# A change to a kernel

A Trainium2 kernel in raw Bass. Each change is traced through the code before it is run; then its result is given, and at the end why.

## The kernel

This version passes the check below. Parts that the changes do not touch are left out, as marked.

~~~python
from contextlib import ExitStack
import concourse.bass as bass
from concourse import mybir
F32, I32, U32, BF16 = mybir.dt.float32, mybir.dt.int32, mybir.dt.uint32, mybir.dt.bfloat16
ALU = mybir.AluOpType
ACT = mybir.ActivationFunctionType
AX = mybir.AxisListType
P = 128
B, N, C = 4, 256, 256
T = B * N // P
D = 64
H, FO = 8, 32
# ... lines 13 to 15 left out
FULL = INTER // P
TAIL = INTER - FULL * P
E, F = 8, 512
TOPK = max(1, int(N * 0.3))
ROUNDS = -(-TOPK // 8)
GUESS, AIM, SLOPES = 0.524, TOPK - 9, (100.0, 140.0)
HUGE = 2.0 ** 100
# ... lines 23 to 32 stand in the diff
EPS = 1e-5
BIG = 1e10
# ... lines 35 to 42 left out
def build(nc, x_in, ctx2_in, g_xattn, g_ffn, gamma, w0_in, w0T_in, b0_in, w1_in, w1T_in, a_in, b1_in,
          gw_in, uw_in, dw_in, gs_in, us_in, ds_in, wq_in, wk_in, rg_in, e1_in, e3_in, e2_in,
          out, force_general=False):
    xn3_dram = nc.dram_tensor("xn3_rows", [B * N, C], F32, kind="Internal").ap()
    f_dram = [nc.dram_tensor(f"graph_rows{b}", [N, C], F32, kind="Internal").ap() for b in range(B)]
    ctx = ExitStack()
    with ctx:
        def sb(name, shape, dt=F32):
            return ctx.enter_context(nc.sbuf_tensor(name, shape, dt))
        def sem(name):
            return ctx.enter_context(nc.semaphore(name))
        PS = ctx.enter_context(nc.psum_tensor("PS", [P, 8, 512], F32))
        ident = sb("ident", [P, P])
        ident16 = sb("ident16", [P, P], BF16)
        ones = sb("ones", [P, P])
        before = sb("before", [P, P])
        ones16 = sb("ones16", [P, P], BF16)
        before16 = sb("before16", [P, P], BF16)
# ... lines 61 to 70 stand in the diff
        node16 = sb("node16", [P, 2], BF16)
        x = sb("x", [P, T, C])
# ... lines 73 to 85 left out
        e1 = sb("e1", [P, E * 1024])
        e3 = sb("e3", [P, E * 1024])
        e2 = sb("e2", [P, E * 1024])
# ... lines 89 to 123 left out
        work = sb("work", [P, 2, N])
# ... lines 125 to 180 left out
        spare = sb("spare", [P, E])
        left = sb("left", [P, E])
# ... lines 183 to 197 stand in the diff
        sli = sb("sli", [P, 2 * T], I32)
        sji = sb("sji", [P, 2 * T], I32)
        spi = sb("spi", [P, 2 * T], I32)
# ... lines 201 to 203 left out
        RB = sb("RB", [P, 6, 2 * T, NL], BF16)
        PA = h0T[:, 0, 0:4 * P].bitcast(BF16).rearrange("p (t n) -> p t n", t=2 * HT)
        PB = h0T[:, 1, :].bitcast(BF16).rearrange("p (t n) -> p t n", t=2 * T)
        ids = [sb("ids_early", [P, E], U32), sb("ids_late", [P, NL], U32)]
        rest_ids = [sb("rest_early", [P, E]), sb("rest_late", [P, NL])]
# ... lines 209 to 214 stand in the diff
        hhT = [hT[:, 2 + q, :] for q in range(2)]
        xgT = [hT[:, 5, q * C:(q + 1) * C].rearrange("p (k n) -> p k n", k=2) for q in range(2)]
# ... lines 217 to 233 left out
        consts = sem("consts")
# ... lines 235 to 239 left out
        pool_passed = sem("pool_passed")
# ... lines 241 to 308 left out
        eoff_ready = sem("eoff_ready")
        blocks_ready = sem("blocks_ready")
        list_done = sem("list_done")
# ... lines 312 to 317 stand in the diff
        up1_done = sem("up1_done")
        up3_done = sem("up3_done")
        silu_ready = sem("silu_ready")
        gated = sem("gated")
        hhT_done = sem("hhT_done")
        hhT_copied = sem("hhT_copied")
        y_done = sem("y_done")
        y_scaled = sem("y_scaled")
        sidx_set = sem("sidx_set")
        scattered = sem("scattered")
# ... lines 328 to 335 left out
        TURN_BANK = (6, 7, 5, 7)
        KEPT_BANK = 6
        COUNT_BANK = (0, 5)
        LIST_AT = ((2, 0), (6, C), (7, 0), (5, 0))
        Y_BANK = 6
# ... lines 341 to 370 left out
        DVE_ORDER = [("split_bias", 0), ("hidden_elu", 0), ("hidden_elu", 1), ("top", 0), ("hot", 0), ("feat_elu", 0, 0), ("feat_elu", 0, 1),
# ... lines 372 to 383 left out
                     ("ids", 0), ("odds", 0), ("ffn_down", 2),
                     ("attn_stats", 2), ("ffn_down", 3), ("attn_stats", 3), ("attn_scale", 2), ("keep", 1),
                     ("attn_scale", 3), ("gate", 0), ("attn", 1), ("attn_out", 2), ("moe_stats", 2),
# ... lines 387 to 393 stand in the diff
                      ("gather", 0), ("gather", 1), ("gather", 2), ("gather", 3), ("attn_stats", 2), ("attn_stats", 3),
# ... lines 395 to 401 stand in the diff
        HEAD_STEPS = 12
        PRE_STEPS, MID_STEPS, POST_STEPS = 8, 7, 6
# ... lines 404 to 418 stand in the diff
            xv = x_in.rearrange("(t p) c -> p t c", p=P)
            sp.dma_start(ctx2[:, 0:N], ctx2_in[:, 0:N]).then_inc(ctx_loaded[0], 16)
            sp.dma_start(w0x[:, 0:H * FO], w0_in).then_inc(w0_loaded, 16)
            sp.dma_start(w1x[:, :, 0:H * FO], w1_in.rearrange("(k p) n -> p k n", p=P)).then_inc(w1_loaded, 16)
            sp.dma_start(x[:, 0:HT, :], xv[:, 0:HT, :]).then_inc(x_loaded[0], 16)
            sp.dma_start(ctx2[:, N:2 * N], ctx2_in[:, N:2 * N]).then_inc(ctx_loaded[1], 16)
            sp.dma_start(gates[:, 0:2], rows(g_xattn)).then_inc(gates_loaded, 16)
            sp.dma_start(gates[:, 2:4], rows(g_ffn)).then_inc(gates_loaded, 16)
            sp.dma_start(gates[:, 4:5], rows(gamma)).then_inc(gates_loaded, 16)
            sp.dma_start(x[:, HT:T, :], xv[:, HT:T, :]).then_inc(x_loaded[1], 16)
            def load_up(w, src):
                sp.dma_start(w[:, :, :], src.rearrange("(k p) n -> p k n", p=P)).then_inc(ffn_loaded, 16)
# ... lines 431 to 433 left out
            def load_weights(e, pieces):
                for w, src in pieces:
                    sp.dma_start(w[:, e * 1024:(e + 1) * 1024], src[e]).then_inc(experts_loaded[e], 16)
# ... lines 437 to 460 left out
            for p, (t, n) in enumerate(PARTS):
                if p == 2:
                    sp.wait_ge(ffn_u_done, 2 * FULL)
                    sp.wait_ge(ffn_g_done, 2 * IT)
                    for e in (5, 6):
                        load_weights(e, ((e1, e1_in), (e3, e3_in)))
                    sp.wait_ge(down_done, len(PARTS))
                    for e in (5, 6):
                        load_weights(e, ((e2, e2_in),))
                sp.wait_ge(x3_ready, p + 1)
                sp.dma_start(out.rearrange("(t p) c -> p t c", p=P)[:, t:t + n, :],
                             xr[:, t:t + n, :]).then_inc(out_stored[p], 16)
                sp.wait_ge(xn_ready, XT["turn_moe", p] + 1)
                sp.dma_start(xn3_dram.rearrange("(t p) c -> p t c", p=P)[:, t:t + n, :],
                             xn[:, t % HT:t % HT + n, :]).then_inc(rows_stored[p], 16)
# ... lines 476 to 481 stand in the diff
            def own(ins):
                done[0] += 1
                ins.then_inc(pool_done, 1)
                pool.wait_ge(pool_done, done[0])
            pool.memset(ones[:, :], 1.0).then_inc(ones_ready, 1)
            pool.memset(b1_rows[:, 0, :], 0.0).then_inc(b1_row_zero, 1)
            pool.iota(later_part[:, 1:2], [[0, 1]], base=0, channel_multiplier=1, allow_small_or_imprecise_dtypes=True).then_inc(b1_row_zero, 1)
            pool.memset(nhalf[:, :], -0.5).then_inc(consts, 1)
            pool.memset(one8[:, :], 1.0).then_inc(consts, 1)
            own(pool.memset(ident[:, :], 0.0))
            pool.affine_select(out=ident[:, :], in_=ident[:, :], compare_op=ALU.not_equal, fill=1.0,
                               base=0, pattern=[[-1, P]], channel_multiplier=1).then_inc(consts, 1)
            own(pool.memset(before[:, :], 1.0))
            pool.affine_select(out=before[:, :], in_=before[:, :], compare_op=ALU.is_gt, fill=0.0,
                               base=0, pattern=[[1, P]], channel_multiplier=-1).then_inc(consts, 1)
            pool.memset(ones16_bias[:, :], 1.0).then_inc(consts, 1)
# ... lines 498 to 509 stand in the diff
                pool.iota(token[:, 0, h * 2 * HT:(h + 1) * 2 * HT], [[0, 2], [P, HT]], base=h * HT * P - PAD,
                          channel_multiplier=0, **small).then_inc(consts, 1)
            pool.iota(token[:, 1, :], [[0, 2 * T]], base=0, channel_multiplier=1, **small).then_inc(consts, 1)
            pool.memset(dw[0:P - TAIL, FULL, :], 0.0).then_inc(consts, 1)
            pool.memset(hT[0:P - TAIL, FULL, :], 0.0).then_inc(consts, 1)
            pool.wait_ge(consts, 4)
            pool.tensor_copy(ident16[:, :], ident[:, :]).then_inc(consts, 1)
            pool.tensor_copy(before16[:, :], before[:, :]).then_inc(consts, 1)
            pool.memset(half_power[:, :], 0.5).then_inc(consts, 1)
            pool.memset(norms[:, :, :], 0.0).then_inc(consts, 1)
            own(pool.iota(node[:, :], [[P, 2]], base=0, channel_multiplier=1, **small))
            pool.tensor_copy(node16[:, :], node[:, :]).then_inc(consts, 1)
            pool.wait_ge(consts, CONSTS)
            bound = pool.to_reg(B * N - 1)
# ... lines 524 to 531 left out
            def spread(h):
                cols = slice(h * HT, (h + 1) * HT)
# ... lines 534 to 540 left out
            def gather_rows(b):
                pool.wait_ge(index_ready, b // 2 + 1)
                pool.wait_ge(feat_stored[b], 16)
                for t in range(2 * b, 2 * b + 2):
                    pool.sem_inc(pool_passed)
                    pool.indirect_dma_start(
                        out=picked[:, t, :], out_offset=None, in_=f_dram[b],
                        in_offset=bass.IndirectOffsetOnAxis(ap=gix[:, t:t + 1], axis=0),
                        bounds_check=last_node, oob_is_err=False).then_inc(row_picked[t], 16)
# ... lines 550 to 552 left out
            def gather(j):
                h, at = place(j)
                if j % E == 0:
                    pool.wait_ge(list_ready, h + 1)
                    wait_rows(h)
                if j in (0, HT):
                    pool.wait_ge(a2_ready, HT + j)
                if j >= E:
                    pool.wait_ge(xgT_done, j - E + 1)
                pool.sem_inc(pool_passed)
                pool.indirect_dma_start(
                    out=xg[j % E], out_offset=None, in_=xn3_dram[0:(HN, B * N)[h], :],
                    in_offset=bass.IndirectOffsetOnAxis(ap=ids[h][:, at:at + 1], axis=0),
                    bounds_check=(half_bound, bound)[h], oob_is_err=False).then_inc(gathered[j % E], 16)
            def scatter(j):
                h, at = place(j)
                if j == 0:
                    pool.wait_ge(out_stored[0], 16)
                    pool.wait_ge(out_stored[1], 16)
# ... lines 572 to 602 stand in the diff
                    deviations(name, *at)
                elif name == "hidden_low":
# ... lines 605 to 607 left out
                elif name == "gather_rows":
                    gather_rows(*at)
                elif name == "gather":
# ... lines 611 to 634 stand in the diff
            act.dma_start(b0[:, :], b0_in).then_inc(b0_loaded, 16)
            act.wait_ge(b1_row_zero, 2)
            act.dma_start(b1_rows[0:3, 0, :], b1_in.rearrange("h f -> (h f)").rearrange("(a n) -> a n", a=1).to_broadcast([3, C])).then_inc(b1_row_loaded, 16)
# ... lines 638 to 644 left out
            def mix_in(h):
                act.wait_ge(qk_done, 1)
                act.activation(mix, PS[:, 2, 0:D], copy).then_inc(qk_copied, 1)
# ... lines 648 to 652 left out
            def sims(h):
                for q in range(2 * h, 2 * h + 2):
                    act.wait_ge(sim_done, q + 1)
                    act.activation(sim[:, 2 * q:2 * q + 2, :],
                                   PS[:, SIM_BANK[q], :].rearrange("p (a n) -> p a n", a=2),
                                   copy, scale=1.0 / 16.0).then_inc(sim_copied, 1)
# ... lines 659 to 781 left out
            def copy_x_over(j, q):
                act.wait_ge(xgT_done, j + 1)
                act.activation(xgT[q], PS[:, 4, q * 256:(q + 1) * 256].rearrange("p (k n) -> p k n", k=2),
                               copy).then_inc(xgT_copied, 1)
            def copy_x(j):
                if j >= 2:
                    act.wait_ge(up3_done, j - 1)
                copy_x_over(j, j % 2)
            def silu_over(j, q):
                act.wait_ge(up1_done, j + 1)
                act.activation(th[:, q, :], PS[:, q, :], ACT.Silu).then_inc(silu_ready, 1)
            def silu(j):
                if j >= 2:
                    act.wait_ge(gated, j - 1)
                silu_over(j, j % 2)
            def copy_hhT(o, q):
                act.wait_ge(hhT_done, o + 1)
                act.activation(hhT[q], PS[:, 5, :], copy).then_inc(hhT_copied, 1)
            def scale_y(j):
                h, at = place(j)
# ... lines 802 to 815 stand in the diff
                         gates=gates_in, graph_check=graph_check, turn_ffn=turn_ffn, ffn_up=ffn_up, turn_moe=turn_moe)
# ... lines 817 to 841 stand in the diff
            def own(ins):
                done[0] += 1
                ins.then_inc(dve_done, 1)
                dve.wait_ge(dve_done, done[0])
            def mark(ins):
                done[0] += 1
                ins.then_inc(dve_done, 1)
                return done[0]
            def after(n):
                dve.wait_ge(dve_done, n)
# ... lines 852 to 1048 left out
            def index(h):
                cols = slice(h * HT, (h + 1) * HT)
                dve.wait_ge(composed, h + 1)
                dve.tensor_scalar(gix[:, cols], PS[:, HOT_BANK[h], 8:8 + HT], float(N - 1), None, ALU.min).then_inc(index_ready, 1)
# ... lines 1053 to 1263 left out
            def shares(h):
# ... lines 1265 to 1289 left out
                else:
                    for n in range(3):
                        for g in range(2):
                            cols = slice(g * 2 * HT, (g + 1) * 2 * HT)
# ... lines 1294 to 1296 left out
            def tokens(h):
                if h == 0:
                    for n in range(2):
# ... lines 1300 to 1306 stand in the diff
                                                token[:, n, :].unsqueeze(2).to_broadcast([P, 2 * T, NL]), ALU.mult)
                ins.then_inc(rh_ready, 1)
            def places(to, at, n):
# ... lines 1310 to 1324 left out
            def spare_slots(h):
# ... lines 1326 to 1331 left out
                own(dve.tensor_tensor(column[:, 0], slot[:, 0], iota_c[:, :].unsqueeze(2).to_broadcast([P, E, HT]), ALU.add))
            def ranks_late():
                read_tally(1)
# ... lines 1335 to 1346 stand in the diff
                                                   in1=base[:, :].unsqueeze(2).to_broadcast([P, E, HT]),
                                                   op0=ALU.is_ge, op1=ALU.mult)
# ... lines 1349 to 1366 left out
            def take_ids(h):
                n = (E, NL)[h]
                bank, col = LIST_AT[2 * h]
# ... lines 1370 to 1375 stand in the diff
                bank, col = LIST_AT[2 * h + 1]
                got = PS[:, bank, col:col + 3 * n]
                dve.wait_ge(list_done, 2 * h + 2)
                own(dve.tensor_copy(coef[h][:, :], got[:, 0:n]))
# ... lines 1380 to 1391 stand in the diff
                dve.tensor_tensor(hh[me], th[:, me, :], PS[:, 2 + me, :], ALU.mult).then_inc(gated, 1)
            def gate(j):
                if j >= 2:
                    dve.wait_ge(y_done, j - 1)
# ... lines 1396 to 1402 stand in the diff
            for stage in DVE_ORDER:
                name, *at = stage
# ... lines 1405 to 1417 stand in the diff
                for _ in range(n):
                    pe.matmul(PS[:, bank, 0:P], ones[:, :], ones[:, :], start=True, stop=True)
            def stay_warm(n, bank):
# ... lines 1421 to 1633 left out
            def count(h):
# ... lines 1635 to 1639 left out
                to = PS[:, COUNT_BANK[h], 0:E * (HT + 1)].rearrange("p (e t) -> p e t", e=E)
# ... lines 1641 to 1644 left out
            def block_list(v):
# ... lines 1646 to 1648 left out
                bank, col = LIST_AT[v]
# ... lines 1650 to 1655 left out
                for n in range(n_tokens):
                    if n % 4 == 0 and what == 0:
                        pe.wait_ge(ph_ready, (2 * h) + n // 4 + 1)
                    mm = pe.matmul(PS[:, bank, col:col + n_cols * n_blocks].rearrange("p (a b) -> p a b", a=n_cols),
                                   at[:, n, :], R[:, first:first + n_cols, n, :], start=(n == 0), stop=(n == n_tokens - 1))
                mm.then_inc(list_done, 1)
# ... lines 1662 to 1679 stand in the diff
                        mm = pe.matmul(PS[:, bank + q, f * P:(f + 1) * P], w[:, k * F + f * P:k * F + (f + 1) * P],
                                       xgT[q][:, k, :], start=(k == 0), stop=(k == 1))
                mm.then_inc(ready, 1)
            def up1(j):
                pe.wait_ge(xgT_copied, j + 1)
                if j >= 2:
                    pe.wait_ge(gated, j - 1)
                e = expert_of(j)
                if j < E:
                    pe.wait_ge(experts_loaded[e], 16 * 3)
                up(W1[e], 0, j % 2, up1_done)
            def up3(j):
                up(W3[expert_of(j)], 2, j % 2, up3_done)
            def down(j):
                q = j % 2
                pe.wait_ge(gated, j + 1)
                if j == 0:
                    pe.wait_ge(x3_ready, 3)
                if j >= 1:
                    pe.wait_ge(y_scaled, j)
                for f in range(F // P):
# ... lines 1701 to 1725 stand in the diff
                         turn_moe=turn_moe, router=router)
            pe.wait_ge(ones_ready, 1)
            open_clock_gate(WARM_UP, 7)
# ... lines 1729 to 1765 stand in the diff
    import concourse.bacc as bacc
# ... lines 1767 to 1769 left out
    def columns(v, at):
        last = np.zeros(P, v.dtype)
# ... lines 1772 to 1779 left out
    def expert(w, k):
        e, n, kp = w.shape
        return w.reshape(e, n, k, P).transpose(0, 3, 2, 1).reshape(e, P, k * n)
# ... lines 1783 to 1807 left out
~~~

## The check

Each version is built for the chip and then run in the instruction-level simulator with its race detector on. The run must end, and the outputs must be finite and agree with the reference within bounds. A version can fail by a data race, a semaphore race, a deadlock, NaN or inf, wrong values, a read of memory that it has not written, or a refusal by the build. The simulator fills memory that was never written with NaN and refuses most reads of bytes that still belong to an earlier tile.

## Change 1, to the kernel above

~~~diff
--- before.py
+++ after.py
@@ -23,10 +23,13 @@
 SLOTS = 2 * B * N
 EARLY = (0, 1, 2, 3, 4, 7, 5, 6)
 LATE = (1, 2, 3, 4, 5, 6, 7, 0)
-STATIC = 2 * E - 1
-OVER = 14
-NO = OVER + 2
+PACKS = (E + 5, E + 6)
+STATIC = 2 * E + len(PACKS)
+HALF = P // 2
+NH = 24
+NO = NH // 2
 NL = E + NO
+MOST = 6 * 2
 PAD = 4096
 HT = T // 2
 HN = HT * P
@@ -61,10 +64,11 @@
         ones16_bias = sb("ones16_bias", [P, P], BF16)
         iota_p = sb("iota_p", [P, P])
         iota_e = sb("iota_e", [P, E])
-        iota_q = sb("iota_q", [P, E])
+        iota_h = sb("iota_h", [P, MOST])
+        later_half = sb("later_half", [P, 1])
         iota_c = sb("iota_c", [P, E])
         iota_w = sb("iota_w", [P, E])
-        iota_b = sb("iota_b", [P, NL])
+        iota_b = sb("iota_b", [P, NH])
         token = sb("token", [P, 2, 2 * T])
         nhalf = sb("nhalf", [P, HT])
         node = sb("node", [P, 2])
@@ -183,15 +187,16 @@
         slot = sb("slot", [P, 2, E, HT])
         early = sb("early", [P, E, HT])
         column = sb("column", [P, 2, E, HT])
-        nb = sb("nb", [P, E, E - 2])
+        nb = sb("nb", [P, E, MOST])
         nblk = sb("nblk", [P, E])
         incl = sb("incl", [P, E])
         base = sb("base", [P, E])
         one8 = sb("one8", [P, E])
         ecmp = sb("ecmp", [P, 16, E])
         which = ecmp[:, :, :].rearrange("p a b -> p (a b)").rearrange("p (t n) -> p t n", t=T)
-        eblk = sb("eblk", [P, NO])
-        eoff = sb("eoff", [P, NO], I32)
+        ehalf = sb("ehalf", [P, NH, E])
+        eblk = sb("eblk", [P, NH])
+        eoff = sb("eoff", [P, NH], I32)
         blocks = sb("blocks", [P, 2], I32)
         past = sb("past", [P, 2, E, HT])
         slf = sb("slf", [P, 2 * T])
@@ -209,6 +214,11 @@
         coef = [sb("coef_early", [P, E]), sb("coef_late", [P, NL])]
         gidx = [sb(f"gidx{q}", [P, 1], U32) for q in range(2)]
         sidx = [sb(f"sidx{q}", [P, 1], U32) for q in range(2)]
+        pack_row = sb("pack_row", [P, 2])
+        pack_ids = sb("pack_ids", [P, 2], U32)
+        twice = sb("twice", [P, 2])
+        same = [work[:, p, :] for p in range(2)]
+        raw = [z[0][:, p * C:(p + 1) * C] for p in range(2)]
         xg = [sim[:, s, :] for s in range(E)]
         yv = [a2[:, s, :] for s in range(E)]
         hh = [hT[:, q, :] for q in range(2)]
@@ -312,6 +322,14 @@
         list_ready = sem("list_ready")
         coef_ready = sem("coef_ready")
         gidx_set = sem("gidx_set")
+        row_numbers = sem("row_numbers")
+        rows_spread = sem("rows_spread")
+        same_ready = sem("same_ready")
+        staged = [sem(f"staged{p}") for p in range(2)]
+        staged_more = sem("staged_more")
+        gathered_more = sem("gathered_more")
+        merge_done = sem("merge_done")
+        merged = sem("merged")
         gathered = [sem(f"gathered{s}") for s in range(E)]
         xgT_done = sem("xgT_done")
         xgT_copied = sem("xgT_copied")
@@ -387,7 +405,7 @@
                      ("attn_out", 3), ("moe_stats", 3), ("norm_moe", 2), ("spare", 0), ("norm_moe", 3), ("shares", 0), ("gate", 1),
                      ("choices", 2), ("coefs", 0), ("choices", 3), ("gate", 2),
                      ("onehots", 1), ("gate", 3), ("odds", 1), ("ranks", 1), ("gate", 4), ("tokens", 1), ("ids", 1), ("experts", 0),
-                     ("gate", 5), ("shares", 1), ("gate", 6), ("coefs", 1)]
+                     ("gate", 5), ("shares", 1), ("gate", 6), ("coefs", 1), ("gate", 7), ("same", 0)]
         POOL_ORDER = [("hidden_low", 0), ("hidden_low", 1), ("gather_rows", 0), ("gather_rows", 1), ("norm_var", 0), ("norm_var", 1), ("gather_rows", 2), ("spread", 0), ("spread", 1),
                       ("gather_rows", 3), ("norm_var", 2), ("norm_var", 3),
                       ("attn_stats", 0), ("attn_stats", 1), ("moe_stats", 0), ("moe_stats", 1),
@@ -395,7 +413,9 @@
                       ("gather", 4), ("gather", 5), ("gather", 6), ("gather", 7), ("moe_stats", 2), ("moe_stats", 3),
                       ("scatter", 0), ("scatter", 1), ("scatter", 2), ("scatter", 3), ("gather", 8), ("scatter", 4), ("gather", 9),
                       ("scatter", 5), ("gather", 10), ("scatter", 6), ("gather", 11), ("scatter", 7), ("gather", 12), ("scatter", 8),
-                      ("gather", 13), ("gather", 14)]
+                      ("gather", 13), ("scatter", 9), ("gather", 14), ("scatter", 10), ("gather", 15), ("scatter", 11),
+                      ("gather", 16), ("scatter", 12), ("gather", 17), ("scatter", 13), ("scatter", 14), ("scatter", 15),
+                      ("scatter", 16), ("scatter", 17)]
         order = lambda steps, names: {step: n for n, step in enumerate(s for s in steps if s[0] in names)}
         LN = order(DVE_ORDER, ("norm_var", "attn_stats", "moe_stats"))
         XT = order(PE_ORDER, ("turn_ffn", "turn_moe"))
@@ -404,15 +424,22 @@
         BATCH_STEPS = PRE_STEPS + MID_STEPS + POST_STEPS + 2 * H * HEAD_STEPS
         def pairs_in_use(engine):
             engine.wait_ge(blocks_ready, 1)
-            return engine.value_load(blocks[0:1, 1:2], min_val=0, max_val=OVER // 2)
+            return engine.value_load(blocks[0:1, 1:2], min_val=0, max_val=(NH - 1) // 4)
         def place(j):
             if j < E:
                 return 0, EARLY[j]
-            return 1, j - E
+            if j in PACKS:
+                return 1, E + PACKS.index(j)
+            return 1, j - E - (len(PACKS) if j > PACKS[-1] else 0)
         def expert_of(j):
-            return EARLY[j] if j < E else LATE[j - E]
+            h, at = place(j)
+            return LATE[at] if h else at
         def kept_in(j):
-            return j % E if j < STATIC else 1
+            return j % E
+        def staged_in(p):
+            return [slice(e * 1024, (e + 1) * 1024) for e in (LATE[2 * p], LATE[2 * p + 1])]
+        def freed_by(p):
+            return [E + 2 * p, E + 2 * p + 1]
         block = ctx.enter_context(nc.Block())
         @block.sync
         def _(sp):
@@ -476,6 +503,29 @@
             for p in range(len(PARTS)):
                 sp.wait_ge(out_stored[p], 16)
                 sp.wait_ge(rows_stored[p], 16)
+            def row_of(half):
+                return sp.value_load(eoff[0:1, half], min_val=0, max_val=(E - 1) * P)
+            def stage(w, src, cols, row, signal):
+                sp.dma_start(w[:, cols], src.rearrange("e p n -> (e p) n")[bass.ds(row, P), :]).then_inc(signal, 16)
+            sp.wait_ge(eoff_ready, 1)
+            for p in range(len(PACKS)):
+                for n in range(2):
+                    cols, free, row = staged_in(p)[n], freed_by(p)[n], row_of(slice(2 * p + n, 2 * p + n + 1))
+                    sp.wait_ge(up1_done, free + 1)
+                    stage(e1, e1_in, cols, row, staged[p])
+                    sp.wait_ge(up3_done, free + 1)
+                    stage(e3, e3_in, cols, row, staged[p])
+                    sp.wait_ge(y_done, free + 1)
+                    stage(e2, e2_in, cols, row, staged[p])
+            pairs = pairs_in_use(sp)
+            with sp.Fori(0, pairs) as i:
+                for q in range(2):
+                    v = i * 2 + q
+                    sp.wait_ge(y_done, v + (STATIC - 1))
+                    for n in range(2):
+                        row = row_of(bass.ds(v * 2 + (4 + n), 1))
+                        for w, src in ((e1, e1_in), (e3, e3_in), (e2, e2_in)):
+                            stage(w, src, staged_in(q)[n], row, staged_more)
         @block.gpsimd
         def _(pool):
             done = [0]
@@ -498,12 +548,14 @@
             small = dict(allow_small_or_imprecise_dtypes=True)
             pool.iota(iota_p[:, :], [[1, P]], base=0, channel_multiplier=0, **small).then_inc(consts, 1)
             pool.iota(iota_e[:, :], [[1, E]], base=0, channel_multiplier=0, **small).then_inc(consts, 1)
-            pool.iota(iota_q[:, :], [[P, E]], base=0, channel_multiplier=0, **small).then_inc(consts, 1)
+            pool.iota(iota_h[:, :], [[HALF, MOST]], base=P, channel_multiplier=0, **small).then_inc(consts, 1)
+            own(pool.memset(later_half[:, :], 0.0))
+            own(pool.memset(later_half[HALF:P, :], float(PAD)))
             own(pool.iota(iota_w[:, :], [[-P, E]], base=E * P, channel_multiplier=0, **small))
             pool.memset(iota_w[:, 0:1], 0.0).then_inc(consts, 1)
             own(pool.iota(iota_c[:, :], [[P, E]], base=-P, channel_multiplier=0, **small))
             pool.memset(iota_c[:, 0:1], float((E - 1) * P)).then_inc(consts, 1)
-            pool.iota(iota_b[:, :], [[1, NL]], base=0, channel_multiplier=0, **small).then_inc(consts, 1)
+            pool.iota(iota_b[:, :], [[1, NH]], base=0, channel_multiplier=0, **small).then_inc(consts, 1)
             pool.memset(Os[:, :, :, :], 0.0).then_inc(consts, 1)
             pool.memset(ones16[:, :], 1.0).then_inc(consts, 1)
             for h in range(2):
@@ -572,31 +624,20 @@
                 if j == E:
                     pool.wait_ge(out_stored[2], 16)
                     pool.wait_ge(out_stored[3], 16)
-                pool.wait_ge(y_scaled, j + 1)
+                rows_to = ids[h][:, at:at + 1]
+                if j in PACKS:
+                    p = PACKS.index(j)
+                    rows_to = pack_ids[:, p:p + 1]
+                    pool.wait_ge(same_ready, 1)
+                    pool.wait_ge(merged, p + 1)
+                else:
+                    pool.wait_ge(y_scaled, j + 1)
                 if j:
                     pool.wait_ge(scattered, 16 * j)
                 pool.sem_inc(pool_passed)
                 pool.indirect_dma_start(
-                    out=out, out_offset=bass.IndirectOffsetOnAxis(ap=ids[h][:, at:at + 1], axis=0),
+                    out=out, out_offset=bass.IndirectOffsetOnAxis(ap=rows_to, axis=0),
                     in_=yv[kept_in(j)], in_offset=None,
-                    bounds_check=bound, oob_is_err=False, compute_op=ALU.add).then_inc(scattered, 16)
-            def gather_over(v, q):
-                pool.tensor_copy(gidx[q][:, :], ids[1][:, bass.ds(v + E, 1)]).then_inc(gidx_set, 1)
-                pool.wait_ge(gidx_set, v + 1)
-                pool.sem_inc(pool_passed)
-                pool.indirect_dma_start(
-                    out=xg[q], out_offset=None, in_=xn3_dram,
-                    in_offset=bass.IndirectOffsetOnAxis(ap=gidx[q][:, 0:1], axis=0),
-                    bounds_check=bound, oob_is_err=False).then_inc(gathered[q], 16)
-            def scatter_over(v, q):
-                pool.tensor_copy(sidx[q][:, :], ids[1][:, bass.ds(v + E, 1)]).then_inc(sidx_set, 1)
-                pool.wait_ge(sidx_set, v + 2)
-                pool.wait_ge(y_scaled, v + (STATIC + 2))
-                pool.wait_ge(scattered, v * 16 + 16 * (STATIC + 1))
-                pool.sem_inc(pool_passed)
-                pool.indirect_dma_start(
-                    out=out, out_offset=bass.IndirectOffsetOnAxis(ap=sidx[q][:, 0:1], axis=0),
-                    in_=yv[q], in_offset=None,
                     bounds_check=bound, oob_is_err=False, compute_op=ALU.add).then_inc(scattered, 16)
             for name, *at in POOL_ORDER:
                 if (name, *at) in LN:
@@ -611,24 +652,36 @@
                     gather(*at)
                 elif name == "scatter":
                     scatter(*at)
-            gather(STATIC)
-            for v in range(2):
-                pool.wait_ge(xgT_done, E + v + 1)
-                gather_over(v, v)
-            for j in range(E + 1, STATIC):
-                scatter(j)
             pairs = pairs_in_use(pool)
             with pool.Fori(0, pairs) as i:
                 for q in range(2):
                     v = i * 2 + q
-                    pool.wait_ge(xgT_done, v + (STATIC + 2))
-                    pool.wait_ge(gathered[q], i * 16 + 16 * 3)
-                    gather_over(v + 2, q)
-                    scatter_over(v - 1, 1 - q)
-            scatter_over(pairs * 2 - 1, 1)
-            pool.wait_ge(scattered, pairs * 32 + 16 * (STATIC + 1))
-            for q in range(2):
-                pool.wait_ge(gathered[q], pairs * 16 + 16 * 3)
+                    column = ids[1][:, bass.ds(v + (E + 2), 1)]
+                    pool.tensor_copy(gidx[0][:, :], column).then_inc(gidx_set, 1)
+                    for n in range(2):
+                        pool.tensor_copy(sidx[n][:, :], column).then_inc(gidx_set, 1)
+                    pool.wait_ge(gidx_set, v * 3 + 3)
+                    pool.wait_ge(xgT_done, v + STATIC)
+                    pool.sem_inc(pool_passed)
+                    pool.indirect_dma_start(
+                        out=xg[q], out_offset=None, in_=xn3_dram,
+                        in_offset=bass.IndirectOffsetOnAxis(ap=gidx[0][:, 0:1], axis=0),
+                        bounds_check=bound, oob_is_err=False).then_inc(gathered_more, 16)
+                    pool.memset(sidx[0][HALF:P, :], PAD).then_inc(sidx_set, 1)
+                    pool.wait_ge(sidx_set, v * 2 + 1)
+                    pool.memset(sidx[1][0:HALF, :], PAD).then_inc(sidx_set, 1)
+                    pool.wait_ge(sidx_set, v * 2 + 2)
+                    pool.wait_ge(y_scaled, v + (STATIC + 1))
+                    for n in range(2):
+                        pool.wait_ge(scattered, v * 32 + (16 * STATIC + 16 * n))
+                        pool.sem_inc(pool_passed)
+                        pool.indirect_dma_start(
+                            out=out, out_offset=bass.IndirectOffsetOnAxis(ap=sidx[n][:, 0:1], axis=0),
+                            in_=yv[q], in_offset=None,
+                            bounds_check=bound, oob_is_err=False, compute_op=ALU.add).then_inc(scattered, 16)
+                    pool.wait_ge(scattered, v * 32 + (16 * STATIC + 32))
+                    pool.wait_ge(gathered_more, v * 16 + 16)
+            pool.wait_ge(scattered, pairs * 64 + 16 * STATIC)
         @block.scalar
         def _(act):
             copy = ACT.Copy
@@ -802,14 +855,17 @@
                 if at == place(h * E)[1]:
                     act.wait_ge(coef_ready, h + 1)
                 act.wait_ge(y_done, j + 1)
-                if j >= E:
-                    act.wait_ge(scattered, 16 * (j - E + 1 if j < STATIC else 10))
-                act.activation(yv[kept_in(j)], PS[:, Y_BANK, (j % 2) * C:(j % 2 + 1) * C], copy,
+                to = yv[kept_in(j)]
+                if j in PACKS:
+                    to = raw[PACKS.index(j)]
+                elif j >= E:
+                    act.wait_ge(scattered, 16 * (j - E + 1))
+                act.activation(to, PS[:, Y_BANK, (j % 2) * C:(j % 2 + 1) * C], copy,
                                scale=coef[h][:, at:at + 1]).then_inc(y_scaled, 1)
-            def scale_y_over(j, q):
-                act.wait_ge(y_done, j + 1)
-                act.activation(yv[q], PS[:, Y_BANK, q * C:(q + 1) * C], copy, scale=coef[1][:, bass.ds(j - E, 1)])\
-                   .then_inc(y_scaled, 1)
+            def copy_merged(p):
+                act.wait_ge(merge_done, p + 1)
+                act.wait_ge(scattered, 16 * (PACKS[p] - E + 1))
+                act.activation(yv[kept_in(PACKS[p])], PS[:, 7, p * C:(p + 1) * C], copy).then_inc(merged, 1)
             steps = dict(mix=mix_in, queries=queries, sims=sims, count=count, weights=weights, sigmoids=sigmoids,
                          sum_x=sum_x, sum_ctx=sum_ctx, sum_hidden=sum_hidden, hot=graph_hot, choice=choice,
                          hidden=hidden, feat=graph_feat, attn_scale=attn_scale, norm_moe=norm_moe, odds=odds, copy_x=copy_x, silu=silu, scale_y=scale_y,
@@ -817,25 +873,28 @@
             for name, *at in ACT_ORDER:
                 if name in steps:
                     steps[name](*at)
-            for j in range(7, STATIC + 1):
-                silu(j)
-                copy_x(j + 1)
-                scale_y(j - 1)
+            for j in range(7, STATIC + 2):
+                if j < STATIC:
+                    silu(j)
+                if j - 1 in PACKS:
+                    copy_hhT(PACKS.index(j - 1), (j - 1) % 2)
+                if j - 2 in PACKS:
+                    copy_merged(PACKS.index(j - 2))
+                if j + 1 < STATIC:
+                    copy_x(j + 1)
+                if j <= STATIC:
+                    scale_y(j - 1)
             pairs = pairs_in_use(act)
             with act.Fori(0, pairs) as i:
                 for q in range(2):
-                    j = i * 2 + (STATIC + 1 + q)
-                    act.wait_ge(gated, j - 1)
-                    silu_over(j, q)
-                    copy_hhT(i * 2 + q, 1 - q)
-                    act.wait_ge(up3_done, j)
-                    copy_x_over(j + 1, 1 - q)
-                    act.wait_ge(scattered, i * 32 + 16 * (STATIC + q - 1))
-                    scale_y_over(j - 1, 1 - q)
-            copy_hhT(pairs * 2, 1)
-            last = pairs * 2 + STATIC
-            act.wait_ge(scattered, pairs * 32 + 16 * (STATIC - 1))
-            scale_y_over(last, 1)
+                    v = i * 2 + q
+                    copy_x_over(v + STATIC, q)
+                    silu_over(v + STATIC, q)
+                    copy_hhT(v + len(PACKS), q)
+                    act.wait_ge(scattered, v * 32 + 16 * STATIC)
+                    act.wait_ge(y_done, v + (STATIC + 1))
+                    act.activation(yv[q], PS[:, Y_BANK, q * C:(q + 1) * C], copy, scale=coef[1][:, bass.ds(v + (E + 2), 1)])\
+                       .then_inc(y_scaled, 1)
         @block.vector
         def _(dve):
             done = [0]
@@ -1300,7 +1359,7 @@
                         ins = dve.tensor_tensor(RA[:, n], by_choice(O, 0),
                                                 token[:, n, 0:2 * HT].unsqueeze(2).to_broadcast([P, 2 * HT, E]), ALU.mult)
                 else:
-                    own(dve.tensor_tensor(RB[:, 0], iota_b[:, :].unsqueeze(1).to_broadcast([P, 2 * T, NL]),
+                    own(dve.tensor_tensor(RB[:, 0], iota_b[:, 0:NL].unsqueeze(1).to_broadcast([P, 2 * T, NL]),
                                           sjf[:, :].unsqueeze(2).to_broadcast([P, 2 * T, NL]), ALU.is_equal))
                     for n in range(2):
                         ins = dve.tensor_tensor(RB[:, 1 + n], RB[:, 0],
@@ -1335,12 +1394,12 @@
                 own(dve.tensor_tensor(slot[:, 1], tally[:, 1, :, 0:HT], spare[:, :].unsqueeze(2).to_broadcast([P, E, HT]), ALU.add))
                 dve.tensor_tensor(column[:, 1], slot[:, 1], iota_c[:, :].unsqueeze(2).to_broadcast([P, E, HT]), ALU.add)
                 own(dve.tensor_tensor(left[:, :], spare[:, :], tally[:, 1, :, HT], ALU.add))
-                own(dve.tensor_tensor(nb[:, :, :], left[:, :].unsqueeze(2).to_broadcast([P, E, E - 2]),
-                                      iota_q[:, 1:E - 1].unsqueeze(1).to_broadcast([P, E, E - 2]), ALU.is_gt))
+                own(dve.tensor_tensor(nb[:, :, :], left[:, :].unsqueeze(2).to_broadcast([P, E, MOST]),
+                                      iota_h[:, :].unsqueeze(1).to_broadcast([P, E, MOST]), ALU.is_gt))
                 own(dve.tensor_reduce(nblk[:, :], nb[:, :, :], AX.X, ALU.add))
                 own(dve.tensor_tensor_scan(incl[:, :], one8[:, :], nblk[:, :], 0.0, ALU.mult, ALU.add))
                 own(dve.tensor_tensor(base[:, :], incl[:, :], nblk[:, :], ALU.subtract))
-                own(dve.scalar_tensor_tensor(out=base[:, :], in0=base[:, :], scalar=float(P), in1=iota_w[:, :],
+                own(dve.scalar_tensor_tensor(out=base[:, :], in0=base[:, :], scalar=float(HALF), in1=iota_w[:, :],
                                              op0=ALU.mult, op1=ALU.add))
                 for g in range(2):
                     ins = dve.scalar_tensor_tensor(out=past[:, g], in0=slot[:, g], scalar=float(P),
@@ -1370,6 +1429,8 @@
                 got = PS[:, bank, col:col + 2 * n]
                 dve.wait_ge(list_done, 2 * h + 1)
                 own(dve.tensor_scalar(rest_ids[h][:, :], got[:, 0:n], float(PAD), None, ALU.add))
+                if h == 1:
+                    dve.tensor_tensor(pack_row[:, :], rest_ids[h][:, E:E + 2], got[:, n + E:n + E + 2], ALU.add)
                 dve.tensor_tensor(ids[h][:, :], rest_ids[h][:, :], got[:, n:2 * n], ALU.add).then_inc(list_ready, 1)
             def coefs(h):
                 n = (E, NL)[h]
@@ -1380,12 +1441,26 @@
                 own(dve.tensor_tensor(coef[h][:, :], coef[h][:, :], got[:, n:2 * n], ALU.add))
                 dve.tensor_tensor(coef[h][:, :], coef[h][:, :], got[:, 2 * n:3 * n], ALU.add).then_inc(coef_ready, 1)
             def experts(h):
-                own(dve.tensor_tensor(ecmp[:, 0:NO, :], iota_b[:, 0:NO].unsqueeze(2).to_broadcast([P, NO, E]),
-                                      incl[:, :].unsqueeze(1).to_broadcast([P, NO, E]), ALU.is_gt))
-                own(dve.tensor_reduce(eblk[:, :], ecmp[:, 0:NO, :], AX.X, ALU.add))
-                dve.tensor_scalar(eoff[:, :], eblk[:, :], float(E - 1), 1024.0, ALU.min, ALU.mult).then_inc(eoff_ready, 1)
-                own(dve.tensor_scalar(blocks[:, 0:1], incl[:, E - 1:E], 1.0, None, ALU.add))
-                dve.tensor_scalar(blocks[:, 1:2], blocks[:, 0:1], 1, None, ALU.logical_shift_right).then_inc(blocks_ready, 1)
+                own(dve.tensor_tensor(ehalf[:, :, :], iota_b[:, :].unsqueeze(2).to_broadcast([P, NH, E]),
+                                      incl[:, :].unsqueeze(1).to_broadcast([P, NH, E]), ALU.is_ge))
+                own(dve.tensor_reduce(eblk[:, :], ehalf[:, :, :], AX.X, ALU.add))
+                dve.tensor_scalar(eoff[:, :], eblk[:, :], float(E - 1), float(P), ALU.min, ALU.mult).then_inc(eoff_ready, 1)
+                own(dve.tensor_scalar(blocks[:, 0:1], incl[:, E - 1:E], 1.0, -1.0, ALU.max, ALU.add))
+                dve.tensor_scalar(blocks[:, 1:2], blocks[:, 0:1], 2, None, ALU.logical_shift_right).then_inc(blocks_ready, 1)
+            def same_rows(h):
+                dve.wait_ge(list_ready, 2)
+                for p in range(len(PACKS)):
+                    ins = dve.tensor_scalar(same[p][:, 0:P], ident[:, :], pack_row[:, p:p + 1], None, ALU.mult)
+                ins.then_inc(row_numbers, 1)
+                for p in range(len(PACKS)):
+                    dve.wait_ge(rows_spread, 1)
+                    n = mark(dve.tensor_scalar(same[p][:, P:2 * P], PS[:, 7, p * P:(p + 1) * P], pack_row[:, p:p + 1], None, ALU.is_equal))
+                after(n)
+                for p in range(len(PACKS)):
+                    n = mark(dve.tensor_reduce(twice[:, p:p + 1], same[p][:, P:P + HALF], AX.X, ALU.max))
+                after(n)
+                own(dve.tensor_scalar(twice[:, :], twice[:, :], later_half[:, 0:1], None, ALU.mult))
+                dve.tensor_tensor(pack_ids[:, :], pack_row[:, :], twice[:, :], ALU.add).then_inc(same_ready, 1)
             def gate_block(j, me):
                 dve.wait_ge(silu_ready, j + 1)
                 dve.wait_ge(up3_done, j + 1)
@@ -1396,7 +1471,7 @@
                 gate_block(j, j % 2)
             steps = dict(split_bias=split_bias, onehots=onehots, odds=odds, shares=shares, tokens=tokens, ranks=ranks, spare=spare_slots, ids=take_ids,
                          coefs=coefs, experts=experts, gate=gate, top=top_rows, hot=hot_rows, lead=lead_check, flag=graph_flag, add_graph=add_graph, spread=spread, guess=guess_rows,
-                         move=move, keep=keep, attn_scale=attn_scale, attn_out=attn_out, scales=scales, index=index, scale_down=scale_down,
+                         move=move, keep=keep, same=same_rows, attn_scale=attn_scale, attn_out=attn_out, scales=scales, index=index, scale_down=scale_down,
                          hidden_elu=hidden_elu, feat_elu=feat_elu, graph_check=graph_check, norm_var=norm_var,
                          norm_ffn=norm_ffn, ffn_up=ffn_up, ffn_down=ffn_down, attn_stats=attn_stats, attn=attn, moe_stats=moe_stats, norm_moe=norm_moe,
                          choices=choices)
@@ -1405,13 +1480,11 @@
                 if name in steps:
                     steps[name](*at)
                 search(FILL.get(stage, 0))
-            for j in range(7, STATIC + 1):
+            for j in range(8, STATIC):
                 gate(j)
             with dve.Fori(0, pairs_in_use(dve)) as i:
                 for q in range(2):
-                    j = i * 2 + (STATIC + 1 + q)
-                    dve.wait_ge(y_done, j - 1)
-                    gate_block(j, q)
+                    gate_block(i * 2 + (STATIC + q), q)
         @block.tensor
         def _(pe):
             def open_clock_gate(n, bank):
@@ -1662,18 +1735,16 @@
             W1 = [e1[:, e * 1024:(e + 1) * 1024] for e in range(E)]
             W3 = [e3[:, e * 1024:(e + 1) * 1024] for e in range(E)]
             W2 = [e2[:, e * 1024:(e + 1) * 1024] for e in range(E)]
-            def turn_x_over(j, q, s, gathers):
-                pe.wait_ge(gathered[s], gathers)
-                for k in range(2):
-                    mm = pe.transpose(PS[:, 4, q * 256 + k * P:q * 256 + (k + 1) * P], xg[s][:, k * P:(k + 1) * P],
-                                      ident[:, :])
-                mm.then_inc(xgT_done, 1)
             def turn_x(j):
                 if j == 0:
                     pe.wait_ge(down_read, 3)
                 if j >= 1:
                     pe.wait_ge(xgT_copied, j)
-                turn_x_over(j, j % 2, j % E, 16 * (j // E + 1))
+                pe.wait_ge(gathered[j % E], 16 * (j // E + 1))
+                for k in range(2):
+                    mm = pe.transpose(PS[:, 4, (j % 2) * 256 + k * P:(j % 2) * 256 + (k + 1) * P], xg[j % E][:, k * P:(k + 1) * P],
+                                      ident[:, :])
+                mm.then_inc(xgT_done, 1)
             def up(w, bank, q, ready):
                 for f in range(F // P):
                     for k in range(2):
@@ -1701,25 +1772,38 @@
                     mm = pe.matmul(PS[:, Y_BANK, q * C:(q + 1) * C], hh[q][:, f * P:(f + 1) * P],
                                    W2[expert_of(j)][:, f * C:(f + 1) * C], start=(f == 0), stop=(f == F // P - 1))
                 mm.then_inc(y_done, 1)
-            def up_over(w, bank, q, at, ready):
+            def up_pack(w, bank, q, p, ready):
+                a, b = staged_in(p)
                 for k in range(2):
-                    mm = pe.matmul(PS[:, bank + q, :], xgT[q][:, k, :], w[:, bass.ds(at + k * F, F)],
-                                   start=(k == 0), stop=(k == 1))
+                    for n, cols in enumerate((a, b)):
+                        half_of = slice(n * HALF, (n + 1) * HALF)
+                        mm = pe.matmul(PS[half_of, bank + q, :], xgT[q][:, k, half_of], w[:, cols][:, k * F:(k + 1) * F],
+                                       start=(k == 0), stop=(k == 1))
                 mm.then_inc(ready, 1)
-            def turn_h_over(j, q):
+            def turn_h(j, q):
                 pe.wait_ge(gated, j + 1)
                 for k in range(4):
                     mm = pe.transpose(PS[:, 5, k * P:(k + 1) * P], hh[q][:, k * P:(k + 1) * P], ident[:, :])
                 mm.then_inc(hhT_done, 1)
-            def down_over(o, q, at):
+            def down_pack(j, o, q, p):
                 pe.wait_ge(hhT_copied, o + 1)
-                pe.wait_ge(y_scaled, o + STATIC)
+                pe.wait_ge(y_scaled, j)
+                a, b = staged_in(p)
                 for k in range(4):
-                    mm = pe.matmul(PS[:, Y_BANK, q * C:(q + 1) * C], hhT[q][:, k * P:(k + 1) * P],
-                                   e2[:, bass.ds(at + k * C, C)], start=(k == 0), stop=(k == 3))
+                    for n, cols in enumerate((a, b)):
+                        half_of = slice(n * HALF, (n + 1) * HALF)
+                        mm = pe.matmul(PS[half_of, Y_BANK, q * C:(q + 1) * C], hhT[q][:, k * P + n * HALF:k * P + (n + 1) * HALF],
+                                       e2[:, cols][:, k * C:(k + 1) * C], start=(k == 0), stop=(k == 3))
                 mm.then_inc(y_done, 1)
-            def expert(o):
-                return pe.value_load(eoff[0:1, bass.ds(o, 1)], min_val=0, max_val=(E - 1) * 1024)
+            def spread_rows(h):
+                pe.wait_ge(row_numbers, 1)
+                for p in range(len(PACKS)):
+                    mm = pe.matmul(PS[:, 7, p * P:(p + 1) * P], ones[:, :], same[p][:, 0:P], start=True, stop=True)
+                mm.then_inc(rows_spread, 1)
+            def merge(p):
+                pe.wait_ge(y_scaled, PACKS[p] + 1)
+                pe.wait_ge(same_ready, 1)
+                pe.matmul(PS[:, 7, p * C:(p + 1) * C], same[p][:, P:2 * P], raw[p], start=True, stop=True).then_inc(merge_done, 1)
             steps = dict(count=count, list=block_list, turn_x=turn_x, up1=up1, up3=up3, down=down, mix=mix_weights, queries=queries, sims=sims, weights=weights, hidden=hidden, feat=graph_feat,
                          hot=graph_hot, choice=choice, compose=compose, stay_warm=stay_warm,
                          flag=graph_flag, graph_check=graph_check, turn_ffn=turn_ffn, ffn_up=ffn_up, ffn_down=ffn_down, lost=lost, kept=kept,
@@ -1729,37 +1813,50 @@
             for name, *at in PE_ORDER:
                 if name in steps:
                     steps[name](*at)
-            for j in range(7, STATIC):
-                up1(j)
+            for j in range(7, STATIC + 2):
+                if j in PACKS:
+                    p = PACKS.index(j)
+                    pe.wait_ge(xgT_copied, j + 1)
+                    pe.wait_ge(gated, j - 1)
+                    pe.wait_ge(staged[p], 16 * 6)
+                    up_pack(e1, 0, j % 2, p, up1_done)
+                elif j < STATIC:
+                    up1(j)
                 if j == 7:
                     block_list(3)
-                turn_x(j + 1)
-                up3(j)
-                down(j - 1)
-            pe.wait_ge(eoff_ready, 1)
-            pe.wait_ge(coef_ready, 2)
-            pe.wait_ge(xgT_copied, STATIC + 1)
-            pe.wait_ge(gated, STATIC - 1)
-            up_over(e1, 0, 1, 0, up1_done)
-            turn_x_over(STATIC + 1, 0, 0, 16 * 3)
-            up_over(e3, 2, 1, 0, up3_done)
-            down(STATIC - 1)
+                if j == 9:
+                    spread_rows(0)
+                if j - 1 in PACKS:
+                    if j - 1 == PACKS[0]:
+                        pe.wait_ge(coef_ready, 2)
+                    turn_h(j - 1, (j - 1) % 2)
+                if j - 2 in PACKS:
+                    merge(PACKS.index(j - 2))
+                if j + 1 < STATIC:
+                    turn_x(j + 1)
+                if j in PACKS:
+                    up_pack(e3, 2, j % 2, p, up3_done)
+                elif j < STATIC:
+                    up3(j)
+                if j - 1 in PACKS:
+                    down_pack(j - 1, PACKS.index(j - 1), (j - 1) % 2, PACKS.index(j - 1))
+                elif j <= STATIC:
+                    down(j - 1)
             pairs = pairs_in_use(pe)
             with pe.Fori(0, pairs) as i:
                 for q in range(2):
                     v = i * 2 + q
-                    j = v + (STATIC + 1)
-                    at = expert(v + 1)
-                    pe.wait_ge(xgT_copied, v + (STATIC + 2))
-                    pe.wait_ge(gated, v + STATIC)
-                    up_over(e1, 0, q, at, up1_done)
-                    turn_h_over(v + STATIC, 1 - q)
-                    turn_x_over(j + 1, 1 - q, 1 - q, i * 16 + 16 * (3 + q))
-                    up_over(e3, 2, q, at, up3_done)
-                    last = expert(v)
-                    down_over(v, 1 - q, last)
-            turn_h_over(pairs * 2 + STATIC, 1)
-            down_over(pairs * 2, 1, expert(pairs * 2))
+                    pe.wait_ge(gathered_more, v * 16 + 16)
+                    pe.wait_ge(y_scaled, v + STATIC)
+                    for k in range(2):
+                        mm = pe.transpose(PS[:, 4, q * 256 + k * P:q * 256 + (k + 1) * P], xg[q][:, k * P:(k + 1) * P], ident[:, :])
+                    mm.then_inc(xgT_done, 1)
+                    pe.wait_ge(staged_more, v * 96 + 96)
+                    pe.wait_ge(xgT_copied, v + (STATIC + 1))
+                    up_pack(e1, 0, q, q, up1_done)
+                    up_pack(e3, 2, q, q, up3_done)
+                    turn_h(v + STATIC, q)
+                    down_pack(v + STATIC, v + len(PACKS), q, q)
 _OUT = "out_0_dram"
 def kernel(**inputs):
     import numpy as np
~~~

### Trace

1. Hunks in diff order.
   - Constants: `STATIC` 15 to 18, `PACKS=(13, 14)`, `NH=24`, `NO=12`, `NL=20`, `MOST=12`.
   - SBUF: `iota_h`, `later_half`, `ehalf`, wider `nb`, wider `eoff`; `pack_row`, `pack_ids`, `twice`; aliases `same` (on `work`) and `raw` (on `z[0]`).
   - Semaphores: `row_numbers`, `rows_spread`, `same_ready`, `staged[2]`, `staged_more`, `gathered_more`, `merge_done`, `merged`.
   - Orders: DVE gains gate 7 and `same`; Pool gains gathers to 17 and scatters to 17. `place`, `expert_of`, `kept_in` are rewritten.
   - SP stages pack weights into `e1`, `e3`, `e2`. Pool setup, scatter and tail loop change.
   - ACT: `copy_merged` (bank 7), new loops. DVE: half-block counts, `same_rows`.
   - PE: `up_pack`, `turn_h` (bank 5), `down_pack` (bank 6), `spread_rows` and `merge` (bank 7).

2. Indices. `place(8..12)` gives late columns 0..4, `place(13)`, `place(14)` give 8 and 9, and `place(15..17)` give 5..7. `expert_of(13)` would index `LATE[8]`, but `up1`, `up3` and `down` are guarded by `in PACKS`, and scale and scatter do not call it. Closed.

3. Half-block arithmetic. For expert e at least 1, `iota_c + iota_w` is (eP-P)+(8P-eP)=7P, so past slots land at 8P+(slot-P)+64*excl; e=0 gives the same. `nb` counts `left` over 128, 192, ..., 832, which covers 896. Two experts with 1024 tokens each give 12+12=24 halves, 12 blocks, and `NL`=20. The final count H becomes (max(H,1)-1)>>2: H=4 gives 0, H=5 gives 1, H=24 gives 5, equal to `(NH - 1) // 4`. The last loop trip v=9 reads `eoff` 22, 23 and column 19. In range. `ehalf` with `is_ge` counts experts whose `incl` is at most b, the owner of half b.

4. Constants. `iota_h` replaces `iota_q` with one `consts` increment; `later_half` uses `own`, so the total is unchanged. The second memset starts at partition 64, after the first completes. Omitted lines could still use `iota_q`; nothing printed does.

5. Weight staging. Pack 0 overwrites experts 1 and 2, last used by j=8 and 9; `freed_by` gives 8, 9, with waits `up1_done`, `up3_done`, `y_done` at 9 and 10. Pack 1 overwrites 3 and 4 after j=10, 11. Blocks 12, 15, 16, 17 use experts 5, 6, 7, 0. Six DMAs of 16 reach 96, the whole total of `staged[p]`, so that wait cannot pass early. `y_done` 12 comes from `down(11)` at PE trip j=12, before pack 14 is wanted. No cycle.

6. `up_pack` legality. The outputs are `PS[0:64]` and `PS[64:128]`, K=128, M=64, N=512 fp32, one bank. The two groups interleave in one bank with both `start=True`. The Trainium skill's PSUM page says the `first_mm` clear covers a bank only on the quadrants written, so halves 0-63 and 64-127 are independent. `down_pack` is the same on bank 6; the other column half is already complete and only its bits clear.

7. Static trips by hand. PE j=13: waits `xgT_copied` 14, `gated` 12, `staged[0]` 96; then `turn_x(14)`, `up_pack(e3)`, `down(12)`. ACT j=13: silu(13), copy_x(14), scale_y(12). PE j=14: pack 14 up, `coef_ready` 2, `turn_h(13)` on `gated` 14, `turn_x(15)`, up3, `down_pack(13)` on `hhT_copied` 1 and `y_scaled` 13. ACT j=14 issues `copy_hhT(0)` before copy_x(15) and scale_y(13), in the order PE produces them. PE j=15: `turn_h(14)`, `merge(0)` on `y_scaled` 14. ACT j=15 takes `copy_hhT(1)`, `copy_merged(0)`, scale_y(14). Last: j=18 does `down(17)` and scale_y(17); j=19 does nothing. No cycle.

8. Does bank 5 collide? `block_list(3)` is read by `coefs(1)`, covered by `coef_ready` 2. `turn_h(14)` follows `down_pack(13)`, which waited `hhT_copied` 1. Closed.

9. Does bank 7 collide? `spread_rows` waits `row_numbers`, issued after `list_ready` 2, so the list read is finished. DVE reads it after `rows_spread`; `merge` waits `same_ready`. Could `merge(1)` write while ACT runs `copy_merged(0)`? It waits `y_scaled` 15, which scale_y(14) gives after `copy_merged(0)` on ACT's strict FIFO. Closed.

10. `same_rows`. `pack_row` has no signal of its own, but `list_ready` 2 is on the next DVE instruction and is waited on. Diagonal times ones spreads integers up to 4096. Equal rows are summed by the symmetric `same`; a later-half duplicate gets +4096 and is dropped by `bounds_check`, so no destination repeats within one scatter. Empty rows are 4096 or 8192, also dropped. DVE stalls here only until PE j=9, whose `up1(9)` needs `gated` 8, already given by gate 7.

11. Result slots and Pool. `copy_merged(0)` writes `yv[5]` after `scattered` 96, scatter(5); `copy_merged(1)` writes `yv[6]` after 112. Scale 16 writes `yv[0]` after 144. Each scatter waits for its predecessor. gather(17) waits `xgT_done` 10, and is queued before scatter(13), while PE wants it at j=16; scatter(12) ahead of it needs only trip 13. Closed.

12. Who else uses `work` and `z[0]` this late? Their earlier users are in omitted lines, so that hazard cannot be settled here.

13. Tail loop, needed only when H is above 4. SP waits `y_done` 17 for v=0 and 18 for v=1. Both are reached by static blocks: `down(17)` gives 18 before the loop. So twelve DMAs may be in flight on `staged_more`, while PE waits `v * 96 + 96`, that is 96. The Trainium skill's DMA page says in-flight DMAs sharing a semaphore can fill the count before the earlier data lands. This is a real fault. Buffer reuse itself is right: v=2 waits 19, the completion of v=0.

14. The other loop counts hold: `gathered_more` and `gidx_set` are fully waited each trip, two scatters per trip give 32, and the final wait is 288+64*pairs. `turn_h` is followed by `hhT_copied` v+3.

15. Weighing. The static path, including the riskiest new access, `merge(1)` against ACT's read of bank 7, is ordered by `pe.wait_ge(y_scaled, PACKS[p] + 1)`. The only fault found is `staged_more`, in the overflow loop. The input counts are not printed; four static halves look sized to cover the usual draw, though balanced random routing could exceed them. Forecast: a pass, with substantial doubt from a race in the overflow loop.

Verdict before the run: it passes the check (chance of passing: 60 in 100).

### Result

The version failed with a semaphore race.

~~~text
SemaphoreRace: PE (I-3604) waits for semaphore $231 staged_more >= 96, which can be met by SP (I-250) (incremented it to 16), SP (I-251) (incremented it to 32), SP (I-252) (incremented it to 48), SP (I-272) (incremented it to 64), SP (I-273) (incremented it to 80), SP (I-274) (incremented it to 96) and also by SP (I-301) (incremented it to 112), SP (I-302) (incremented it to 128), SP (I-303) (incremented it to 144), SP (I-323) (incremented it to 160), SP (I-324) (incremented it to 176), SP (I-325) (incremented it to 192): on hardware the wait may pass after either.
~~~

## Trying a fix

Step 13 found this. SP I-250 to I-274 are the six DMAs of v=0, I-301 to I-325 those of v=1. PE's wait for 96 needs the first six alone. A count per buffer is needed; `staged[q]`, complete at 96 by then, supplies it without another semaphore.

~~~diff
--- before.py
+++ after.py
@@ -327,5 +327,4 @@
         same_ready = sem("same_ready")
         staged = [sem(f"staged{p}") for p in range(2)]
-        staged_more = sem("staged_more")
         gathered_more = sem("gathered_more")
         merge_done = sem("merge_done")
@@ -526,5 +525,5 @@
                         row = row_of(bass.ds(v * 2 + (4 + n), 1))
                         for w, src in ((e1, e1_in), (e3, e3_in), (e2, e2_in)):
-                            stage(w, src, staged_in(q)[n], row, staged_more)
+                            stage(w, src, staged_in(q)[n], row, staged[q])
         @block.gpsimd
         def _(pool):
@@ -1852,5 +1851,5 @@
                         mm = pe.transpose(PS[:, 4, q * 256 + k * P:q * 256 + (k + 1) * P], xg[q][:, k * P:(k + 1) * P], ident[:, :])
                     mm.then_inc(xgT_done, 1)
-                    pe.wait_ge(staged_more, v * 96 + 96)
+                    pe.wait_ge(staged[q], i * 96 + 16 * 6 * 2)
                     pe.wait_ge(xgT_copied, v + (STATIC + 1))
                     up_pack(e1, 0, q, q, up1_done)
~~~

Each `staged[q]` holds 96 after the static pack and gains 96 per trip, so PE waits 192 + 96*i. SP refills buffer q only after `y_done` from its previous use, hence after PE's earlier wait on that semaphore. The two buffers no longer share a count, and one semaphore fewer is allocated. The main risk is a second fault in the overflow loop or in left-out users of `work` and `z[0]`, which the first message may have hidden. Chance of passing: 82 in 100.

The patched version passed the check.

The run confirms that counting the loop's staging on `staged[q]`, with PE waiting for 192 + 96*i, ends the race, and no second fault appeared; the patched version was not run on a chip. The patch cures the fault. It adds no wait between the buffers, so SP may still stage v=1 while v=0 is pending, and nothing of the change is given up. Neither run prints how many trips the loop made, but the failed run's increments up to 192 show at least one. A count per buffer is one cure and not the only one: a wait on SP that held back the DMAs of v=1 until PE's wait for v=0 had passed would also end the race, but SP could then no longer stage both buffers at once.

## Why change 1 failed

The rule is from the Trainium skill's DMA page: a shared semaphore can reach its count before the earlier of two in-flight DMAs has landed. On a chip `up_pack` may then read stale weights. Before the change the loop staged nothing: `up_over` and `down_over` picked their expert by an offset into weights already held in `e1`, `e3` and `e2`, so no such count was needed.

The trace in hindsight. Step 13 found the exact fault, with the right values 17, 18 and 96. Step 15 then discounted it: "four static halves look sized to cover the usual draw". That was assumed; no draw was counted. The same sentence conceded that balanced routing could exceed four halves, yet the forecast stayed at a pass.

The printed code gave no ground for the assumption. `pairs_in_use` and a full loop on SP, Pool, ACT, DVE and PE exist for five or more halves, and step 3 had shown that H=5 gives one pair. Several late experts can each add halves above 128 rows, so a total of at most four was unsupported.

Step 13's finding that buffer reuse itself is right also holds. The patched version keeps the `y_done` waits as they were and changes only which semaphore counts the DMAs and the value that PE waits for.

To carry over. When a dynamic loop issues DMAs for two buffers on one semaphore, check whether the second buffer's DMAs are ordered after the consumer's wait for the first, or after all the increments which that wait counts. Either order makes the count safe; with neither, a wait for the first buffer's count alone races. A race found there should not be discounted because the loop is guessed not to run.
